# A change to a kernel

A Trainium2 kernel in raw Bass. Each change is traced through the code before it is run; then its result is given, and at the end why.

## The inputs

From the reference program:

~~~python
kernel_name = 'mk_gnn_resnorm_d4_gnn_r8_260f5a'
~~~

The reference program's inputs, by name, type and shape:

~~~text
x: float32 [1250, 512]
src: int32 [21250]
dst: int32 [21250]
edge_attr_4: float32 [21250, 4]
edge_attr_8: float32 [21250, 8]
L0_gnn_W_gat: float32 [512, 512]
L0_gnn_att_src: float32 [8, 64]
L0_gnn_att_dst: float32 [8, 64]
L0_gnn_gat_bias: float32 [512]
L0_gnn_bn_gamma: float32 [512]
L0_gnn_bn_beta: float32 [512]
L0_gnn_W_skip: float32 [512, 512]
L0_gnn_b_skip: float32 [512]
L1_gnn_W_up0: float32 [128, 128]
L1_gnn_W_up1: float32 [128, 128]
L1_gnn_W_mlp1: float32 [8, 64]
L1_gnn_W_mlp2: float32 [64, 64]
L1_gnn_W_mlp3: float32 [64, 64]
L1_gnn_W_mlp4: float32 [64, 512]
L1_gnn_W_out0: float32 [256, 128]
L1_gnn_W_out1: float32 [256, 128]
L2_gnn_W: float32 [512, 512]
L2_gnn_a: float32 [1024, 1]
L2_gnn_base_w: float32 [512, 512]
L2_gnn_spline_w: float32 [512, 512, 8]
L3_gnn_w: float32 [512, 1024]
~~~

## The kernel

This version passes the check below. Parts that the changes do not touch are left out, as marked.

~~~python
import numpy as np
import concourse.bass as bass
from concourse import mybir
from contextlib import ExitStack
N, D, E = 1250, 512, 21250
H, C = 8, 64
MUL, HID = 128, 64
NP, NB = 125, 10
KT = D // 128
EC = E // NP
GT = 4
GS = GT * 128
# ... lines 13 to 33 left out
HB = NB // 2
# ... lines 35 to 38 left out
        self.eng, self.sem, self.n, self.i, self.per, self.at = eng, sem, 0, None, 0, 0
    def link(self, ins):
        ins.then_inc(self.sem, 1)
        self.at += 1
        if self.i is None:
            self.n, self.at = self.n + self.at, 0
            self.eng.wait_ge(self.sem, self.n)
        else:
            self.eng.wait_ge(self.sem, self.i * self.per + (self.n + self.at))
# ... lines 48 to 52 left out
        self.i, self.per, self.at = i, per, 0
# ... lines 54 to 56 left out
        self.i, self.at = None, 0
def build(nc, a, out):
# ... lines 59 to 63 left out
    X = mybir.AxisListType.X
    ctx = ExitStack()
    with ctx:
        def sb(name, shape, dt=f32):
            return ctx.enter_context(nc.sbuf_tensor(name, shape, dt))
        def dram(name, shape, dt=f32):
            return nc.dram_tensor(name, shape, dt, kind="Internal").ap()
        def sem(name):
            return ctx.enter_context(nc.semaphore(name))
        recs = dram("recs", ((G + 2) * GS, RW))
        as_rows = dram("as_rows", (2 * H, N))
        uv_rows = dram("uv_rows", (2 * H, N))
# ... lines 76 to 89 left out
        ident = sb("ident", [128, 128])
# ... lines 91 to 101 left out
        arena = sb("arena", [128, ARENA])
        def at(off, shape, dt=f32):
            size = int(np.prod(shape[1:]))
            words = size if dt in (f32, f32r, i32, u32) else (size + 1) // 2
            assert off + words <= ARENA
            v = arena[:shape[0], off:off + words]
            if dt != f32:
                v = v.bitcast(dt)
            if len(shape) == 3:
                v = v.rearrange("p (a b) -> p a b", a=shape[1])
            if len(shape) == 4:
                v = v.rearrange("p (a b c) -> p a b c", a=shape[1], b=shape[2])
            return v
        PS = ctx.enter_context(nc.psum_tensor("PS", [128, 8, 512], f32))
# ... lines 116 to 135 left out
        w_gat, w_skip = at(18000, [128, KT, D]), at(20048, [128, KT, D])
        att_d = at(22096, [128, KT, 2 * H])
        wgT = at(26000, [128, KT, D])
        h_sb = at(23120, [NP, NB, D])
# ... lines 140 to 150 left out
        uv = sb("uv", [NP, NB, 2 * H])
# ... lines 152 to 169 left out
        nslot = sb("nslot", [128, 2])
        ohtmp = sb("ohtmp", [128, NP])
        cnt_ev = at(28300, [NP, 2, N], u16)
        nomask = at(13000, [NP, NB, N], bf16)
        as_b = at(2000, [NP, 2, N])
        junk = at(4600, [NP, 2, N], bf16)
        uvrow_sb = at(8000, [2 * H, N])
        UV = at(0, [NP, 2, 2, N])
        wt = at(5000, [NP, WR, N])
        OT = at(13000, [128, KT, N])
        hs = at(19300, [NP, NB, 3 * C])
        rrow = at(21400, [128, N])
        fT = at(5900, [2 * 8, 2, GS])
# ... lines 183 to 188 left out
        scl1 = sb("scl1", [128, KT])
        shf1 = sb("shf1", [128, KT])
        acc = at(0, [128, NDB * 256])
        ring = at(10240, [128, 2 * GT, D])
        xT1 = at(14336, [128, KT, N])
        xup_st = at(19500, [NP, 2, D])
# ... lines 195 to 202 left out
        gslot = sb("gslot", [128, 2, TP * RW])
        P50 = at(0, [NP, NB, N])
        UV2 = at(12500, [NP, 2, N])
# ... lines 206 to 212 stand in the diff
        junk2 = at(18800, [NP, 2, N], bf16)
        aggr = at(16600, [128, KT, N])
        rden2 = at(21700, [128, N])
        Psum = at(25500, [NP, N])
        aggT = at(0, [128, KT, N])
        basis = at(5000, [128, 2, KT * HB * NP])
        w_sp = at(12500, [128, 2, KT * D])
        sv, sa, sbb, sa2, sb2 = (at(o, [128, KT * HB * NP]) for o in (10000, 16600, 19100, 21600, 24100))
        cen = sb("cen", [128, NSPL])
        cslot = sb("cslot", [128, 2])
        w_l3 = at(0, [128, 2 * KT, D])
        cnt50 = at(4100, [NP, NB, N])
        z_sb = at(16700, [NP, NB, D])
        fin = at(21900, [NP, 2, D])
# ... lines 227 to 258 left out
        s_gelu_ok = sem("s_gelu_ok")
# ... lines 260 to 278 left out
        s_max_stage = sem("s_max_stage")
# ... lines 280 to 292 left out
        s_p_ok = sem("s_p_ok")
# ... lines 294 to 297 left out
        s_pv_done = sem("s_pv_done")
# ... lines 299 to 320 left out
        s_wt_ps = sem("s_wt_ps")
# ... lines 322 to 328 left out
        s_t_ok = sem("s_t_ok")
        s_tot_ok = sem("s_tot_ok")
        s_tpw_ps = sem("s_tpw_ps")
        s_uv2_in = sem("s_uv2_in")
        s_uv2_ok = sem("s_uv2_ok")
        s_uv_free = sem("s_uv_free")
        s_uv_in0 = sem("s_uv_in0")
        s_uv_in1 = sem("s_uv_in1")
        s_uv_ok = sem("s_uv_ok")
        s_uvrow_ok = sem("s_uvrow_ok")
        s_uvt2_ps = sem("s_uvt2_ps")
        s_uvt_ps = sem("s_uvt_ps")
# ... lines 341 to 343 left out
        s_wa_cp = sem("s_wa_cp")
        s_wdiag_zero = sem("s_wdiag_zero")
        s_w0_in = sem("s_w0_in")
# ... lines 347 to 353 stand in the diff
        s_x_in = sem("s_x_in")
        s_x_ok = sem("s_x_ok")
        s_xt1_cp = sem("s_xt1_cp")
# ... lines 357 to 376 left out
        def kview(w):
            return w.rearrange("(k p) n -> p k n", p=128)
        def bass_row(v, p):
            return v.rearrange("(a n) -> a n", a=1).to_broadcast([p, v.shape[0]])
        @block.sync
        def _(sp):
            sp.dma_start(dsti, a["dst"].rearrange("(p e) -> p e", p=NP)).then_inc(s_dst_in, 16)
# ... lines 384 to 392 left out
            sp.dma_start(w_gat, kview(a["L0_gnn_W_gat"])).then_inc(s_w0_in, 16)
            sp.dma_start(w_skip, kview(a["L0_gnn_W_skip"])).then_inc(s_w0_in, 16)
# ... lines 395 to 410 left out
            sp.wait_ge(s_scattered0, 16 * SB * (ROUNDS // 2 + 1))
            sp.wait_ge(s_scattered1, 16 * SB * (ROUNDS // 2))
# ... lines 413 to 436 stand in the diff
            sp.dma_start(w_up1, a["L1_gnn_W_up1"]).then_inc(s_w1_in, 16)
            sp.dma_start(w_m4[0:HID, :], a["L1_gnn_W_mlp4"]).then_inc(s_w1_in, 16)
            sp.dma_start(w_m4[HID:128, :], a["L1_gnn_W_mlp4"]).then_inc(s_w1_in, 16)
            sp.dma_start(w_o0, kview(a["L1_gnn_W_out0"])).then_inc(s_w1_in, 16)
            sp.dma_start(w_o1, kview(a["L1_gnn_W_out1"])).then_inc(s_w1_in, 16)
# ... lines 442 to 444 left out
            def load_h3(pair, par):
                sp.dma_start(h3[:, par, :], h3_rows[bass.ds(pair, 1), :, :].rearrange("q p n -> (q p) n"))\
                  .then_inc(s_h3_in0 if par == 0 else s_h3_in1, 16)
            def load_recs(pair, par):
                sp.dma_start(gld[:, par, :, :], recs.rearrange("(i g p t) k -> i p g (t k)", g=2, p=128, t=GT)
                             [bass.ds(pair, 1), :, :, :].rearrange("i p g k -> (i p) g k"))\
# ... lines 451 to 454 left out
            with sp.Fori(0, G // 4 - 1) as i:
# ... lines 456 to 462 left out
            for half in range(2):
                sp.wait_ge(s_sp_free, 10 * half + 1)
                sp.dma_start(w_sp[:, 0, :].rearrange("p (k n) -> p k n", k=KT), kview(a["base_wT"])).then_inc(s_wsp_in0, 16)
                with sp.Fori(0, NSPL // 2) as i:
                    for par in range(2):
                        slot = 1 - par
                        sp.wait_ge(s_sp_free, i * 2 + (9 * half + par + 2))
                        sp.dma_start(w_sp[:, slot, :].rearrange("p (k n) -> p k n", k=KT),
                                     spl[bass.ds(i * 2 + par, 1), :, :, :].rearrange("q p k n -> (q p) k n"))\
# ... lines 472 to 474 left out
            sp.dma_start(w_l3, kview(a["w_l3T"])).then_inc(s_wl3_in, 16)
# ... lines 476 to 480 left out
        def _(pool):
# ... lines 482 to 508 left out
            def scatter_round(j, sl, n_staged, n_out):
# ... lines 510 to 514 left out
                pool.tensor_copy(stage_rec[:, sl, :, :], rec[:, bass.ds(j * SB, SB), :]).then_inc(s_staged, 1)
# ... lines 516 to 537 left out
            pool.wait_ge(s_gelu_ok, 1)
# ... lines 539 to 563 left out
        def _(pe):
# ... lines 565 to 583 left out
            def uv_transposes(src, nr, done, b0):
                for b in range(NB):
                    ins = t.transpose(PS[:nr, b0 + b // 4, (b % 4) * NP:(b % 4 + 1) * NP], src[:, b, 0:nr], ident[:NP, :NP])
                ins.then_inc(done, 1)
# ... lines 588 to 617 left out
            def quad_rows(w, xt, q, bank, done):
                n0, n1 = q * 512, min(N, (q + 1) * 512)
# ... lines 620 to 623 left out
            def row_part(q):
# ... lines 625 to 627 left out
                n0, n1 = q * 512, min(N, (q + 1) * 512)
                t.matmul(PS[:2 * H, 2 + q % 2, 0:n1 - n0], sel_r[:], rows4[:, n0:n1], start=True, stop=True).then_inc(s_rows_ps, 1)
            def w_transposed(c):
                if c >= 2:
                    pe.wait_ge(s_wa_cp, c - 1)
                for k in range(KT):
                    ins = t.transpose(PS[:, 2 + c % 2, k * 128:(k + 1) * 128], w_gat[:, k, c * 128:(c + 1) * 128], ident[:])
                ins.then_inc(s_wt_ps, 1)
# ... lines 636 to 643 left out
            pe.wait_ge(s_wa_cp, KT)
# ... lines 645 to 648 left out
            ins.then_inc(s_wt_ps, 1)
            pe.wait_ge(s_order_cp, 2)
            t.matmul(PS[:NDB, 3, 0:1], gbase_e[0:1, :], ones[0:1, 0:1], start=True, stop=True).then_inc(s_gc_ps, 1)
            for j in range(ROUNDS):
# ... lines 653 to 655 left out
                if j == ROUNDS - 4:
                    pe.wait_ge(s_wa_cp, KT + 1)
# ... lines 658 to 669 left out
            pe.wait_ge(s_h_cp, HB)
# ... lines 671 to 678 left out
            def count_groups(g0, pairs):
                with pe.Fori(0, pairs) as i:
                    for par in range(2):
# ... lines 682 to 684 left out
                        for k in range(GT):
                            for q in range(3):
                                n0, n1 = q * 512, min(N, (q + 1) * 512)
# ... lines 688 to 699 left out
            for b in range(NB + HB):
# ... lines 701 to 709 left out
                if b < HB:
                    gat_block(HB + b)
                else:
                    skip_block(b - HB)
            count_groups(2 * (NB + HB), G // 2 - NB - HB)
            pe.wait_ge(s_cnt_flushed, G + 2)
            for b in range(NB):
# ... lines 717 to 719 left out
                for j in range(NB):
                    ins = t.transpose(PS[:NP, 3 * (b % 2) + j // 4, (j % 4) * NP:(j % 4 + 1) * NP],
                                      cnt_f[:, b % 2, j * NP:(j + 1) * NP], ident[:NP, :NP])
# ... lines 723 to 725 left out
            def feat_transposes(n):
                for q in range(2):
                    pe.wait_ge(s_fs_ok, n + (q + 1))
                    for k in range(GT):
                        ins = t.transpose(PS[:16, 6 + q, k * 128:(k + 1) * 128], fsl[:, q, k, :], ident[:])
# ... lines 731 to 745 left out
                for q in range(2):
                    pe.wait_ge(s_hid_ok, n3 + (4 + q + 1))
            feat_transposes(0)
# ... lines 749 to 756 stand in the diff
                for par in range(2):
                    pe.wait_ge(s_hs_ok, i * 2 + (par + 1))
                    pe.wait_ge(s_head_free, i * 2 + (par + 1))
                    for sblk in range(NB):
                        pe.wait_ge(s_p_ok, i * (2 * NB) + (par * NB + sblk + 1))
                        for q in range(3):
                            n0, n1 = q * 512, min(N, (q + 1) * 512)
                            ins = t.matmul(PS[:, 3 * par + q, 0:n1 - n0], hs[:, sblk, par * C:par * C + 2 * C],
# ... lines 765 to 770 stand in the diff
                    ins = t.transpose(PS[:NP, 6 + b % 2, k * 128:(k + 1) * 128], OT[:, k, b * NP:(b + 1) * NP], ident[:])
                ins.then_inc(s_o_ps, 1)
            def x1_transposes(b):
# ... lines 774 to 776 left out
                for k in range(4):
                    src = x_sb[:, b, 0:MUL] if k == 0 else x_sb[:, b, MUL + k - 1:D:3]
                    ins = t.transpose(PS[:, 4 + b % 2, k * 128:k * 128 + NP], src, ident[:NP, :NP])
# ... lines 780 to 790 left out
            pe.wait_ge(s_gelu_ok, 1)
# ... lines 792 to 830 left out
            with pe.Fori(0, G // 4 - 1) as i:
# ... lines 832 to 836 left out
            def x2_transposes(b):
# ... lines 838 to 840 left out
                for k in range(KT):
                    ins = t.transpose(PS[:, 6 + b % 2, k * 128:k * 128 + NP], x_sb[:, b, k * 128:(k + 1) * 128], ident[:NP, :NP])
                ins.then_inc(s_xt2_ps, 1)
            def msg_transposes(b):
                for h in range(2):
                    if b >= 2:
                        pe.wait_ge(s_mt_cp, 2 * (b - 2) + h + 1)
                    for k in range(4):
                        c0 = (4 * b + k) * 256 + h * 128
                        ins = t.transpose(PS[:, 2 * (b % 2) + h, k * 128:(k + 1) * 128], acc[:, c0:c0 + 128], ident[:])
                    ins.then_inc(s_mt_ps, 1)
            msg_transposes(0)
            for b in range(NB):
# ... lines 854 to 864 left out
                ins.then_inc(s_y1_ps, 1)
                if b >= 2:
# ... lines 867 to 873 stand in the diff
            pe.wait_ge(s_xt2_cp, NB)
            quad_rows(wa2, xT2, 2, 2, s_r4_ps)
            for q in range(3):
                n0, n1 = q * 512, min(N, (q + 1) * 512)
                pe.wait_ge(s_r4_cp, 4 + q)
                t.matmul(PS[:NP, 3 + q, 0:n1 - n0], sel_r[:, 1:2].to_broadcast([128, NP]), rows4b[:, n0:n1], start=True, stop=True)\
                    .then_inc(s_st_ps, 1)
            for b in range(NB):
                ins = t.matmul(PS[:NP, 6, b * 2:(b + 1) * 2], rows4b[:, b * NP:(b + 1) * NP], sel_r[:, 0:2], start=True, stop=True)
            ins.then_inc(s_cols2_ps, 1)
# ... lines 884 to 895 stand in the diff
                    ins = t.matmul(PS[:, b0 + q, 0:n1 - n0], w, P50[:, k, n0:n1], start=(k == 0), stop=(k == NB - 1))
                return ins
# ... lines 898 to 911 left out
            for q in range(3):
                n0, n1 = q * 512, min(N, (q + 1) * 512)
                ins = t.matmul(PS[:, q, 0:n1 - n0], ones[:NP, 0:128], Psum[:, n0:n1], start=True, stop=True)
# ... lines 915 to 919 left out
            def spline_step(slot, first, last):
                for b in range(HB):
                    for k in range(KT):
                        ins = t.matmul(PS[:NP, b, :], basis[:, slot, (k * HB + b) * NP:(k * HB + b + 1) * NP],
                                       w_sp[:, slot, k * D:(k + 1) * D], start=(first and k == 0), stop=(last and k == KT - 1),
                                       skip_group_check=True)
                ins.then_inc(s_sp_free, 1)
            for half in range(2):
                if half:
                    pe.wait_ge(s_y2_cp, HB)
# ... lines 930 to 932 left out
                with pe.Fori(0, NSPL // 2) as i:
# ... lines 934 to 973 left out
        def _(act):
            A = nc.scalar.activation
            def ln_sqrt(layer, b):
                act.wait_ge(s_ln_var, (layer - 1) * NB + b + 1)
                A(rstd[:, b:b + 1], mv[:, b, 1:2], ACT.Sqrt, bias=epsc[:NP, :]).then_inc(s_ln_sd, 1)
            def evac_T(dst, done, copied, banks, layer=0, then=None):
                if layer:
                    ln_sqrt(layer, 0)
                for b in range(NB):
# ... lines 983 to 985 left out
                    A(dst[:, :, b * NP:(b + 1) * NP],
                      PS[:, banks[b % 2], :].rearrange("p (k n) -> p k n", k=KT)[:, :, 0:NP], ACT.Copy).then_inc(copied, 1)
# ... lines 988 to 991 left out
            def evac_uv(dst, nr, b0, ok, done):
                act.wait_ge(done, 1)
                for q in range(3):
                    n0, n1 = q * 4 * NP, min(N, (q + 1) * 4 * NP)
                    ins = A(dst[:, n0:n1], PS[:nr, b0 + q, 0:n1 - n0], ACT.Copy)
                ins.then_inc(ok, 1)
# ... lines 998 to 1007 left out
            def gat_out(b):
                act.wait_ge(s_h_ps, b + 1)
                A(h_sb[:, b, :], PS[:NP, 6 + b % 2, :], ACT.Copy).then_inc(s_h_cp, 1)
            def w_transposed(c):
                act.wait_ge(s_wt_ps, c + 1)
                A(wgT[:, c, :], PS[:, 2 + c % 2, :], ACT.Copy).then_inc(s_wa_cp, 1)
            for b in range(NB):
                act.wait_ge(s_xt_ps, b + 1)
                A(xT[:, :, b * NP:(b + 1) * NP],
                  PS[:, 4 + b % 2, :].rearrange("p (k n) -> p k n", k=KT)[:, :, 0:NP], ACT.Copy).then_inc(s_xt_cp, 1)
            for c in range(KT):
                w_transposed(c)
            act.wait_ge(s_wt_ps, KT + 1)
            act.wait_ge(s_const0, 1)
            A(wa[:, :, 0:2 * H], PS[:, 2, 0:KT * 2 * H].rearrange("p (k n) -> p k n", k=KT), ACT.Copy).then_inc(s_wa_cp, 1)
            def quad_out(q, bank):
                n0, n1 = q * 512, min(N, (q + 1) * 512)
                act.wait_ge(s_r4_ps, q + 1)
                A(rows4[:, n0:n1], PS[:, bank, 0:n1 - n0], ACT.Copy).then_inc(s_r4_cp, 1)
            def rows_out(q):
                n0, n1 = q * 512, min(N, (q + 1) * 512)
                act.wait_ge(s_rows_ps, q + 1)
                A(rows16[:, n0:n1], PS[:2 * H, 2 + q % 2, 0:n1 - n0], ACT.Copy).then_inc(s_rows_cp, 1)
# ... lines 1031 to 1044 left out
            def last_onehot(par, g, n, n3):
# ... lines 1046 to 1049 left out
                A(nslot[:, par:par + 1], pslot[:, par, 2 * GT - 1:2 * GT], ACT.Copy, scale=-1.0).then_inc(s_nslot_ok, 1)
                act.wait_ge(s_nslot_ok, n3 + 1)
                A(ohtmp[:], iota_dst[:], ACT.Abs, bias=nslot[:, par:par + 1]).then_inc(s_nslot_ok, 1)
                act.wait_ge(s_nslot_ok, n3 + 2)
                A(oh_dst[:, par * GT + GT - 1, 0:NP], ohtmp[:], ACT.Relu, scale=-1.0, bias=1.0).then_inc(s_oha_ok, 1)
                act.wait_ge(s_oha_ok, n)
            def counts_out(par, n):
# ... lines 1057 to 1059 left out
                A(cnt_ev[:, par, :], psv, ACT.Copy).then_inc(s_cnt_left, 1)
# ... lines 1061 to 1067 left out
            for b in range(NB + HB):
                count_groups(2 * b, 1)
                if b == 0:
                    act.wait_ge(s_cols_ps, 1)
                    A(sc[:].rearrange("p b n -> p (b n)"), PS[:NP, 6, 0:NB * 2 * H], ACT.Copy).then_inc(s_cols_cp, 1)
                if b < HB:
                    gat_out(HB + b)
                else:
                    act.wait_ge(s_skip_ps, b - HB + 1)
                    A(x_sb[:, b - HB, :], PS[:NP, 6 + (b - HB) % 2, :], ACT.Copy).then_inc(s_skip_cp, 1)
            count_groups(2 * (NB + HB), G // 2 - 1 - NB - HB)
# ... lines 1079 to 1081 left out
            for b in range(NB):
                act.wait_ge(s_cntt_ps, b + 1)
                for q in range(3):
                    j0, j1 = 4 * q, min(NB, 4 * q + 4)
                    ins = A(cnt_s[:, j0:j1, b * NP:(b + 1) * NP],
                            PS[:NP, 3 * (b % 2) + q, 0:(j1 - j0) * NP].rearrange("p (j n) -> p j n", n=NP), ACT.Copy)
# ... lines 1088 to 1090 left out
            def feat_in(n):
                for q in range(2):
                    act.wait_ge(s_ft_ps, n + (q + 3))
                    A(fT[:, q, :], PS[:16, 6 + q, :], ACT.Copy).then_inc(s_ft_cp, 1)
            def edge_silu(n, n3, n8, ahead):
                for l in range(3):
                    if l == 2 and ahead:
                        feat_in(n + 2)
                    for q in range(2):
# ... lines 1100 to 1102 left out
                        A(hid[:, q, l, :], PS[:, 4 + q, :], ACT.Silu, scale=sc0 if l == 0 else sc1).then_inc(s_hid_ok, 1)
                for q in range(2):
                    act.wait_ge(s_hid_ok, n3 + (4 + q + 1))
                    act.dma_start(h3_rows[bass.ds(n + q, 1), :, :].rearrange("q p n -> (q p) n"), hid[:, q, 2, :])\
                       .then_inc(s_h3_out0 if q == 0 else s_h3_out1, 16)
            feat_in(0)
            with act.Fori(0, G // 4 - 1) as i:
                edge_silu(i * 2, i * 6, i * 16, True)
            edge_silu(G // 2 - 2, (G // 2 - 2) * 3, 16 * (G // 4 - 1), False)
# ... lines 1112 to 1118 stand in the diff
                pv = PS[:, 3 * par:3 * par + 3, :].rearrange("p a n -> p (a n)")[:, 0:N]
                if par == 0:
                    act.wait_ge(s_norm_ok, i + 1)
                A(rrow[num:num + C, :], pv[den:den + C, :], ACT.Copy)
                A(OT[num:num + C, bass.ds(i, 1), :].rearrange("p a n -> p (a n)"), pv[num:num + C, :], ACT.Copy)\
                    .then_inc(s_head_free, 1)
            h5 = h_sb.rearrange("p b (h c) -> p b h c", h=H)
            def next_features(h, par):
                act.wait_ge(s_pv_done, h * NB + WR)
                c0 = (1 - par) * 2 * C
                A(hs[:, :, c0:c0 + C], h5[:, :, bass.ds(h + 1, 1), :].rearrange("p b h c -> p b (h c)"), ACT.Copy)\
                    .then_inc(s_hs_ok, 1)
            def act_head(h, par, before, fill):
                for sblk in range(NB):
                    act.wait_ge(s_t_ok, h * NB + (sblk + 1))
                    A(wt[:, sblk % WR, :], wt[:, sblk % WR, :], ACT.Exp, bias=c2[:, par, sblk:sblk + 1]).then_inc(s_e_ok, 1)
# ... lines 1135 to 1138 left out
            for par in range(2):
                A(hs[:, :, par * 2 * C:par * 2 * C + C], h5[:, :, par, :], ACT.Copy).then_inc(s_hs_ok, 1)
            act_head(0, 0, None, False)
            with act.Fori(0, H // 2 - 1) as i:
                act_head(i * 2 + 1, 1, (i * 2, i, 0), True)
                act_head(i * 2 + 2, 0, (i * 2 + 1, i, 1), True)
            act_head(H - 1, 1, (H - 2, H // 2 - 1, 0), False)
            evac_head(H - 1, H // 2 - 1, 1)
# ... lines 1147 to 1155 stand in the diff
                    act.wait_ge(s_xup_out0 if b % 2 == 0 else s_xup_out1, 16 * (b // 2))
                A(xup_st[:, b % 2, :], PS[:NP, 2 + b % 2, :], ACT.Copy, scale=float(MUL) ** -0.5).then_inc(s_xup_cp, 1)
            evac_T(xT1, s_xt1_ps, s_xt1_cp, (4, 5), 1, xup_out)
            act.wait_ge(s_w1_in, 16 * 6)
            A(w_o0[:, 1, :], w_o0[:, 1, :], ACT.Copy, scale=3.0 ** -0.5).then_inc(s_wo_ok, 1)
            def x2_in(b):
                act.wait_ge(s_xt2_ps, b + 1)
                A(xT2[:, :, b * NP:(b + 1) * NP],
                  PS[:, 6 + b % 2, :].rearrange("p (k n) -> p k n", k=KT)[:, :, 0:NP], ACT.Copy).then_inc(s_xt2_cp, 1)
            m5 = msgT.rearrange("p (h j) (b n) -> p h j b n", h=2, n=DB)
            def msg_in(b):
                for h in range(2):
                    act.wait_ge(s_mt_ps, 2 * b + h + 1)
                    A(m5[:, h, :, 4 * b:4 * b + 4, :].rearrange("p j b n -> p b j n"),
                      PS[:, 2 * (b % 2) + h, :].rearrange("p (b j n) -> p b j n", b=4, n=DB), ACT.Copy).then_inc(s_mt_cp, 1)
# ... lines 1171 to 1179 left out
            for q in range(3):
                n0, n1 = q * 512, min(N, (q + 1) * 512)
                act.wait_ge(s_r4_ps, 4 + q)
                A(rows4b[:, n0:n1], PS[:, q, 0:n1 - n0], ACT.Copy).then_inc(s_r4_cp, 1)
            for q in range(3):
                n0, n1 = q * 512, min(N, (q + 1) * 512)
                act.wait_ge(s_st_ps, q + 1)
# ... lines 1187 to 1197 stand in the diff
                    act.wait_ge(s_p2_ok, k - 1)
                A(e2[:, k % 2, :], t2[:, k % 2, :], ACT.Exp, bias=c2[:, 0, k:k + 1]).then_inc(s_e2_ok, 1)
            for b0, f, done in ((0, 0, 1), (3, 1, 2), (3, 2, 4), (0, 3, 5)):
                act.wait_ge(s_l2_agg, done)
                A(aggr[:, f, :], PS[:, b0:b0 + 3, :].rearrange("p a n -> p (a n)")[:, 0:N], ACT.Copy).then_inc(s_l2_cp, 1)
            HW = HB * NP
            for half in range(2):
                av = aggT[:, :, half * HW:(half + 1) * HW]
# ... lines 1206 to 1209 left out
                A(as3(basis[:, 0, :]), av, ACT.Silu).then_inc(s_silu_ok, 1)
                with act.Fori(0, NSPL // 2) as i:
                    for par in range(2):
                        act.wait_ge(s_cslot_ok, i * 2 + (8 * half + par + 1))
                        A(as3(sv), av, ACT.Abs, scale=KAPPA / STEP, bias=cslot[:, par:par + 1]).then_inc(s_sv_ok, 1)
# ... lines 1215 to 1218 left out
            def z_out(b):
                act.wait_ge(s_z_ps, b + 1)
                A(z_sb[:, b, :], PS[:NP, 5 + b % 2, :], ACT.Copy).then_inc(s_z_cp, 1)
# ... lines 1222 to 1225 left out
        def _(dve):
# ... lines 1227 to 1263 left out
            v.tensor_tensor(tot_e[:, 1:NDB], cum_e[:, 1:NDB, EC - 1], cum_e[:, 0:NDB - 1, EC - 1], ALU.subtract).then_inc(s_tot_ok, 1)
# ... lines 1265 to 1336 left out
            dve.sem_inc(s_cnt_flushed, 2)
            dve.sem_inc(s_cnt_ps, 2)
            dve.sem_inc(s_cnt_left, 2)
            dve.sem_inc(s_h3_out0, 16)
            dve.sem_inc(s_h3_out1, 16)
            dve.sem_inc(s_ft_ps, 2)
# ... lines 1343 to 1387 left out
            def self_loops(op):
                for b in range(NB):
                    d = cnt_s[:, b, b * NP:(b + 1) * NP]
                    ins = v.tensor_tensor(d, d, ident[:NP, :NP], op)
                link(ins)
            self_loops(ALU.add)
            dve.sem_inc(s_asb_free, 2)
            dve.sem_inc(s_max_stage, 1)
            with dve.Fori(0, H // 2) as i:
                ch.enter(i, 2 * NB)
                for par in range(2):
                    dve.wait_ge(s_asb_in0 if par == 0 else s_asb_in1, i * 16 + 16)
                    for b in range(NB):
                        dve.nop(nofuse=True)
                        (link if b == NB - 1 else ch.trail)(
                             v.tensor_tensor_reduce(out=junk[:, b % 2, :], in0=nomask[:, b, :], in1=as_b[:, par, :], scale=1.0,
                                                    scalar=NEG, op0=ALU.add, op1=ALU.max, accum_out=mx1[:, b:b + 1]))
                    v.tensor_copy(mxh[:, bass.ds(i * 2 + par, 1), :].rearrange("p a b -> p (a b)"), mx1[:]).then_inc(s_asb_free, 1)
# ... lines 1406 to 1408 left out
            dve.sem_inc(s_max_stage, 1)
            def softmax_terms(nh, center, neigh, mxv, guard):
# ... lines 1411 to 1413 left out
                link(v.scalar_tensor_tensor(mt, mt, SLOPE, mt, ALU.mult, ALU.max))
                link(v.tensor_tensor(uv[:, :, 0:nh], center, mt3, ALU.subtract))
                link(v.scalar_tensor_tensor(uv[:, :, nh:2 * nh], center, SLOPE, mt3, ALU.mult, ALU.subtract))
                v.tensor_scalar(sc8[:, 0:nh, :], neigh, 1.0 - SLOPE, None, ALU.mult)
                link(v.tensor_scalar(sc2[:, 0:nh, :], neigh, SLOPE, None, ALU.mult))
# ... lines 1419 to 1421 left out
            dve.sem_inc(s_uv_ok, 1)
            dve.sem_inc(s_uv_free, 2)
# ... lines 1424 to 1435 stand in the diff
                v.scalar_tensor_tensor(dst, e, 1.0, cm, ALU.min, ALU.mult).then_inc(ok, 1)
            def first_step(h, i, par, sblk):
                if sblk == 0:
                    v.tensor_copy(c8[:, par, :], sc8[:, bass.ds(h, 1), :].rearrange("p a b -> p (a b)"))
                    link(v.tensor_copy(c2[:, par, :], sc2[:, bass.ds(h, 1), :].rearrange("p a b -> p (a b)")))
                    dve.wait_ge(s_uv_in0 if par == 0 else s_uv_in1, i * 32 + 32)
                dve.wait_ge(s_pv_done, h * NB + (sblk + 1))
                t_tile(wt[:, sblk % WR, :], UV[:, par, 0, :], UV[:, par, 1, :], c8[:, par, sblk:sblk + 1], s_t_ok)
            def recip(i):
# ... lines 1445 to 1447 left out
                o_i = OT[:, bass.ds(i, 1), :].rearrange("p a n -> p (a n)")
                v.tensor_tensor(o_i, o_i, rrow, ALU.mult).then_inc(s_norm_ok, 1)
            def dve_head(h, i, par, last=False, rec=None):
                for sblk in range(NB):
# ... lines 1452 to 1456 left out
                    p_tile(wt[:, sblk % WR, :], wt[:, sblk % WR, :], cnt_s[:, sblk, :], s_p_ok)
                    if sblk + LEAD == NB:
                        dve.wait_ge(s_t_ok, h * NB + NB)
                        dve.sem_inc(s_uv_free, 1)
# ... lines 1461 to 1465 left out
            with dve.Fori(0, H // 2 - 1) as i:
# ... lines 1467 to 1471 left out
            def bn_part(k):
                for q in range(5):
                    ins = v.bn_stats(bst1[:, k, q, :], OT[:, k, q * (N // 5):(q + 1) * (N // 5)])
                return ins
# ... lines 1476 to 1485 stand in the diff
                ins = v.bn_aggr(mv1[:, k, :], bst1[:, k, :, :].rearrange("p q n -> p (q n)"))
            ins.then_inc(s_var_ok, 1)
            dve.wait_ge(s_bnsd_ok, 1)
            link(v.reciprocal(scl1[:], scl1[:]))
            link(v.tensor_tensor(scl1[:], scl1[:], bnp[:, 1, :], ALU.mult))
            link(v.tensor_tensor(shf1[:], mv1[:, :, 0], bnp[:, 0, :], ALU.add))
            link(v.tensor_tensor(shf1[:], bnp[:, 0, :], shf1[:], ALU.subtract))
            link(v.tensor_tensor(shf1[:], shf1[:], scl1[:], ALU.mult))
            v.tensor_tensor(shf1[:], shf1[:], bnp[:, 2, :], ALU.add).then_inc(s_bn_ok, 1)
# ... lines 1495 to 1497 left out
            def layernorm(layer, add, had=0):
                n0 = (layer - 1) * NB
                for b in range(NB + 1):
# ... lines 1501 to 1503 left out
                    if b >= 1:
                        dve.wait_ge(s_ln_sd, n0 + b)
                        link(v.reciprocal(rstd[:, b - 1:b], rstd[:, b - 1:b]))
                        v.tensor_scalar(x_sb[:, b - 1, :], x_sb[:, b - 1, :], mv[:, b - 1, 0:1], rstd[:, b - 1:b],
                                        ALU.subtract, ALU.mult).then_inc(s_x_ok, 1)
                dve.wait_ge(s_x_ok, n0 + NB)
# ... lines 1510 to 1516 left out
            dve.sem_inc(s_prod_ok, TP)
            dve.sem_inc(s_scat_done, 4)
            dve.sem_inc(s_gsum_ok, 4)
            def slot_of(m):
                return (m % 2) * GT + m // 2
            def products(m, par, n, n_pair, n_gath):
# ... lines 1523 to 1536 left out
                v.tensor_tensor(pr[:, :, 1:4, :], w[:, 1:4:2, :].unsqueeze(2).to_broadcast([128, 2, 3, MUL]),
                                xg[:, 1:4, :].unsqueeze(1).to_broadcast([128, 2, 3, MUL]), ALU.mult).then_inc(s_prod_ok, 1)
# ... lines 1539 to 1544 left out
            def two_groups(i, par, last=False):
                for m in range(TP):
                    if m % 4 == 0:
                        word = dve.value_load(gpk[0:1, m // 4, bass.ds(i * 2 + par, 1)], min_val=0, max_val=64 ** 4 - 1)
# ... lines 1549 to 1555 left out
            with dve.Fori(0, G // 4 - 1) as i:
# ... lines 1557 to 1561 left out
            dve.sem_inc(s_acc_done, 1)
            oscale = SILU2 * HID ** -0.5 * (2 * MUL) ** -0.5 / 10.0
            def add2(b):
                dve.wait_ge(s_y1_ps, b + 1)
                v.scalar_tensor_tensor(x_sb[:, b, 0:MUL], PS[:NP, 4 + b % 2, 0:MUL], oscale, x_sb[:, b, 0:MUL], ALU.mult, ALU.add)
                xv = x_sb[:, b, MUL:D].rearrange("p (u m) -> p m u", m=3)
                v.scalar_tensor_tensor(xv, PS[:NP, 4 + b % 2, MUL:D].rearrange("p (m u) -> p m u", m=3), oscale, xv,
                                       ALU.mult, ALU.add).then_inc(s_y1_cp, 1)
                dve.wait_ge(s_y1_cp, b + 1)
            layernorm(2, add2)
            link(v.tensor_scalar(nomask2, cnt_s[:], 0.0, NEG, ALU.is_equal, ALU.mult))
            dve.wait_ge(s_st_ok, 3)
            for b in range(NB):
                (link if b in (0, NB - 1) else ch.trail)(
                     v.tensor_tensor_reduce(out=junk2[:, b % 2, :], in0=nomask2[:, b, :], in1=st_b, scale=1.0, scalar=NEG,
                                            op0=ALU.add, op1=ALU.max, accum_out=mx1[:, b:b + 1]))
            link(v.scalar_tensor_tensor(mx1[:], mx1[:], 0.5 * NEG, mx1[:], ALU.is_gt, ALU.mult))
            dve.wait_ge(s_cols2_cp, 1)
            softmax_terms(1, sc[:, :, 0:1], sc[:, :, 1:2].rearrange("p b h -> p h b"), mx1[:].unsqueeze(2), True)
            v.tensor_copy(c8[:, 0, :], sc8[:, 0, :])
# ... lines 1582 to 1588 stand in the diff
                    dve.wait_ge(s_psum_ok, j - 1)
                v.tensor_tensor(Psum, P50[:, 0, :] if j == 1 else Psum, P50[:, j, :], ALU.add).then_inc(s_psum_ok, 1)
            for k in range(NB + 1):
                if k < NB:
                    t_tile(t2[:, k % 2, :], UV2[:, 0, :], UV2[:, 1, :], c8[:, 0, k:k + 1], s_t2_ok)
# ... lines 1594 to 1599 left out
            link(v.tensor_reduce(deg[:], cd, X, ALU.add))
            link(v.tensor_scalar(cen[:], cen[:], -KAPPA, KAPPA * (1.0 + 1.0 / STEP), ALU.mult, ALU.add))
# ... lines 1602 to 1608 left out
            for half in range(2):
                cols = slice(half * HB * NP, (half + 1) * HB * NP)
                v.tensor_tensor(aggT[:, :, cols], aggr[:, :, cols],
                                rden2[:, cols].unsqueeze(1).to_broadcast([128, KT, HB * NP]), ALU.mult).then_inc(s_aggT_ok, 1)
            dve.wait_ge(s_aggT_ok, 2)
            for half in range(2):
                with dve.Fori(0, NSPL // 2) as i:
                    ch.enter(i, 4)
                    for par in range(2):
                        slot = 1 - par
                        v.tensor_copy(cslot[:, par:par + 1], cen[:, bass.ds(i * 2 + par, 1)]).then_inc(s_cslot_ok, 1)
                        dve.wait_ge(s_sv_ok, i * 2 + (8 * half + par + 1))
                        v.tensor_scalar(sa, sv, 2 * KAPPA, 2 * KAPPA, ALU.min, ALU.subtract).then_inc(s_sa_ok, 1)
                        v.tensor_scalar(sbb, sv, KAPPA, KAPPA, ALU.min, ALU.subtract).then_inc(s_sa_ok, 1)
                        dve.wait_ge(s_sq2_ok, i * 4 + (16 * half + 2 * par + 1))
                        link(v.tensor_tensor(sa2, sa2, sa, ALU.mult))
                        dve.wait_ge(s_sq2_ok, i * 4 + (16 * half + 2 * par + 2))
                        link(v.tensor_tensor(sb2, sb2, sbb, ALU.mult))
                        dve.wait_ge(s_sp_free, i * 2 + (9 * half + par + 2))
                        v.scalar_tensor_tensor(basis[:, slot, :], sb2, 4.0, sa2, ALU.mult, ALU.subtract).then_inc(s_basis_ok, 1)
                ch.leave(NSPL // 2)
                dve.wait_ge(s_sp_free, 9 * half + 11)
                if half == 0:
                    for b in range(HB):
                        v.tensor_tensor(x_sb[:, b, :], x_sb[:, b, :], PS[:NP, b, :], ALU.add).then_inc(s_y2_cp, 1)
                    dve.wait_ge(s_y2_cp, HB)
                    for b in range(HB):
                        ln_stats(b)
            def add3(b):
                v.tensor_tensor(x_sb[:, b, :], x_sb[:, b, :], PS[:NP, b - HB, :], ALU.add).then_inc(s_y2_cp, 1)
# ... lines 1639 to 1642 left out
            def add4(b):
                dve.wait_ge(s_y3_ps, b + 1)
                v.tensor_scalar(fin[:, b % 2, :], PS[:NP, b % 2, :], deg[:, b:b + 1], None, ALU.mult).then_inc(s_fin_ok, 1)
# ... lines 1646 to 1677 left out
~~~

## The check

Each version is built for the chip and then run in the instruction-level simulator with its race detector on. The run must end, and the outputs must be finite and agree with the reference within bounds. A version can fail by a data race, a semaphore race, a deadlock, NaN or inf, wrong values, a read of memory that it has not written, or a refusal by the build. The simulator fills memory that was never written with NaN and refuses most reads of bytes that still belong to an earlier tile. The race detector takes semaphore waits and drains, with what follows from them, as order. Queue order serves between TensorE's matmuls and transposes, except in the row-tile case below; on another engine it does not order a compute instruction's write after an earlier compute instruction's read, whatever the distance. It also counts as data races, when nothing orders them, two engines on one PSUM bank and 32-partition quadrant, reads included; two matmuls from different row tiles of one tiling mode into one bank and quadrant; and two Pool instructions in which different Q7 cores both read or both write the same 16 partitions, the cores being counted from each operand's start partition. A wait on an engine's compute instruction covers its earlier compute instructions. Most reads of SBUF or PSUM bytes last written under another tensor's name are refused, padding included.

## Change 1, to the kernel above

~~~diff
--- before.py
+++ after.py
@@ -206,7 +206,9 @@
         t2, e2 = at(15000, [NP, 2, N]), at(17500, [NP, 2, N])
         wa2 = sb("wa2", [128, KT, 32])
         rows4b = at(0, [128, N])
-        w_l2, a_b, tmp2 = at(13000, [128, KT, D]), at(15048, [128, 2, D]), at(16072, [128, D])
+        w_l2a, w_l2b = at(0, [128, 3, D]), at(7000, [128, D])
+        w2T = at(9300, [128, KT, D])
+        a2r, a2 = sb("a2r", [2 * KT, 128]), sb("a2", [128, 2, KT])
         xT2 = at(20480, [128, KT, N])
         st_b = at(10800, [NP, N])
         nomask2 = at(12100, [NP, NB, N], bf16)
@@ -347,7 +349,6 @@
         s_wl2_in = sem("s_wl2_in")
         s_wl3_in = sem("s_wl3_in")
         s_small_in = sem("s_small_in")
-        s_wa2_ok = sem("s_wa2_ok")
         s_r4_cp = sem("s_r4_cp")
         s_wsp_in0 = sem("s_wsp_in0")
         s_wsp_in1 = sem("s_wsp_in1")
@@ -413,24 +414,26 @@
             sp.dma_start(rec_sb[:], recs.rearrange("(g p t) k -> p g (t k)", p=128, t=GT)).then_inc(s_recs_in, 16)
             sp.wait_ge(s_rows_out, 16)
             sp.wait_ge(s_max_stage, 1)
+            wl2 = kview(a["L2_gnn_W"])
+            sp.dma_start(w_l2a, wl2[:, 0:3, :]).then_inc(s_wl2_in, 16)
+            sp.dma_start(w_l2b, wl2[:, 3, :]).then_inc(s_wl2_in, 16)
+            sp.dma_start(a2r[:], a["L2_gnn_a"].rearrange("(r p) k -> r (p k)", p=128)).then_inc(s_wl2_in, 16)
             with sp.Fori(0, H // 2) as i:
                 for par in range(2):
                     sp.wait_ge(s_asb_free, i * 2 + (par + 1))
                     sp.dma_start(as_b[:, par, :], as_rows[bass.ds(i * 2 + par, 1), :].to_broadcast([NP, N]))\
                       .then_inc(s_asb_in0 if par == 0 else s_asb_in1, 16)
-            sp.wait_ge(s_max_stage, 2)
-            sp.dma_start(w_l2, kview(a["L2_gnn_W"])).then_inc(s_wl2_in, 16)
-            av = a["L2_gnn_a"].rearrange("(q n) k -> q (n k)", q=2)
-            for q in range(2):
-                sp.dma_start(a_b[:, q, :], av[q:q + 1, :].to_broadcast([128, D])).then_inc(s_wl2_in, 16)
             sp.wait_ge(s_uvrow_ok, 1)
             sp.dma_start(uv_rows, uvrow_sb).then_inc(s_rows_out, 16)
             sp.wait_ge(s_rows_out, 32)
-            with sp.Fori(0, H // 2) as i:
+            sp.wait_ge(s_uv_free, 2)
+            for q in range(2):
+                sp.dma_start(UV[:, 1, q, :], uv_rows[1 + q * H:2 + q * H, :].to_broadcast([NP, N])).then_inc(s_uv_in1, 16)
+            with sp.Fori(0, H // 2 - 1) as i:
                 for par in range(2):
-                    sp.wait_ge(s_uv_free, i * 2 + (par + 1))
+                    sp.wait_ge(s_uv_free, i * 2 + (par + 3))
                     for q in range(2):
-                        sp.dma_start(UV[:, par, q, :], uv_rows[bass.ds(i * 2 + (par + q * H), 1), :].to_broadcast([NP, N]))\
+                        sp.dma_start(UV[:, par, q, :], uv_rows[bass.ds(i * 2 + (par + 2 + q * H), 1), :].to_broadcast([NP, N]))\
                           .then_inc(s_uv_in0 if par == 0 else s_uv_in1, 16)
             sp.wait_ge(s_norm_ok, H // 2 + 1)
             sp.dma_start(w_up0, a["L1_gnn_W_up0"]).then_inc(s_w1_in, 16)
@@ -749,8 +752,33 @@
             with pe.Fori(0, G // 4 - 1) as i:
                 edge_layers(i * 2, i * 6, True)
             edge_layers(G // 2 - 2, (G // 2 - 2) * 3, False)
+            pe.wait_ge(s_wl2_in, 48)
+            t.transpose(PS[:, 6, 0:2 * KT], a2r[:], ident[:2 * KT, :2 * KT]).then_inc(s_wt_ps, 1)
+            for c in range(KT):
+                if c >= 2:
+                    pe.wait_ge(s_wa_cp, KT + c + 1)
+                for k in range(KT):
+                    wk = w_l2a[:, k, c * 128:(c + 1) * 128] if k < 3 else w_l2b[:, c * 128:(c + 1) * 128]
+                    ins = t.transpose(PS[:, 2 + c % 2, k * 128:(k + 1) * 128], wk, ident[:])
+                ins.then_inc(s_wt_ps, 1)
+            pe.wait_ge(s_wa_cp, 2 * KT + 2)
+            for m in range(KT):
+                for c in range(KT):
+                    ins = t.matmul(PS[:, 2, m * 2:(m + 1) * 2], w2T[:, c, m * 128:(m + 1) * 128], a2[:, :, c],
+                                   start=(c == 0), stop=(c == KT - 1))
+            ins.then_inc(s_wt_ps, 1)
+            def row_products(q, col):
+                for b in range(NB):
+                    ins = t.matmul(PS[:NP, 3 * q + b // 4, (b % 4) * NP:(b % 4 + 1) * NP],
+                                   uv[:, b, col:col + 1].to_broadcast([NP, NP]), ident[:NP, :NP], start=True, stop=True)
+                    if b % 4 == 3 or b == NB - 1:
+                        ins.then_inc(s_uvt2_ps, 1)
             pe.wait_ge(s_uv_ok, 1)
-            uv_transposes(uv, 2 * H, s_uvt_ps, 0)
+            pe.wait_ge(s_wa_cp, 2 * KT + 3)
+            for q in range(2):
+                row_products(q, q * H)
+            pe.wait_ge(s_uv2_in, 6)
+            uv_transposes(uv, 2 * H, s_uvt_ps, 5)
             pe.wait_ge(s_uvrow_ok, 1)
             pe.wait_ge(s_hs1_ok, 1)
             with pe.Fori(0, H // 2) as i:
@@ -765,6 +793,8 @@
                                            wt[:, sblk % WR, n0:n1], start=(sblk == 0), stop=(sblk == NB - 1))
                         ins.then_inc(s_pv_done, 1)
             def back(b):
+                if b == HB:
+                    pe.wait_ge(s_gelu_ok, 2)
                 if b >= 2:
                     pe.wait_ge(s_o_cp, b - 1)
                 for k in range(KT):
@@ -867,7 +897,6 @@
                     x2_transposes(b - 2)
             for b in range(NB - 2, NB):
                 x2_transposes(b)
-            pe.wait_ge(s_wa2_ok, 1)
             pe.wait_ge(s_xt2_cp, NB - 1)
             quad_rows(wa2, xT2, 0, 0, s_r4_ps)
             quad_rows(wa2, xT2, 1, 1, s_r4_ps)
@@ -884,12 +913,8 @@
             pe.wait_ge(s_uv2_ok, 1)
             pe.wait_ge(s_st_ok, 3)
             for q in range(2):
-                for b in range(NB):
-                    ins = t.matmul(PS[:NP, 3 * q + b // 4, (b % 4) * NP:(b % 4 + 1) * NP],
-                                   uv[:, b, q:q + 1].to_broadcast([NP, NP]), ident[:NP, :NP], start=True, stop=True)
-                    if b % 4 == 3 or b == NB - 1:
-                        ins.then_inc(s_uvt2_ps, 1)
-            pe.wait_ge(s_uv2_in, 6)
+                row_products(q, q)
+            pe.wait_ge(s_uv2_in, 12)
             def agg_part(w, b0, k):
                 for q in range(3):
                     n0, n1 = q * 512, min(N, (q + 1) * 512)
@@ -1112,7 +1137,21 @@
             act.wait_ge(s_h3_out0, 16 * (G // 4 + 1))
             act.wait_ge(s_h3_out1, 16 * (G // 4 + 1))
             act.sem_inc(s_mlp_done, 2)
-            evac_uv(uvrow_sb, 2 * H, 0, s_uvrow_ok, s_uvt_ps)
+            act.wait_ge(s_wt_ps, KT + 2)
+            A(a2[:].rearrange("p q t -> p (q t)"), PS[:, 6, 0:2 * KT], ACT.Copy).then_inc(s_wa_cp, 1)
+            for c in range(KT):
+                act.wait_ge(s_wt_ps, KT + c + 3)
+                A(w2T[:, c, :], PS[:, 2 + c % 2, :], ACT.Copy).then_inc(s_wa_cp, 1)
+            act.wait_ge(s_wt_ps, 2 * KT + 3)
+            A(wa2[:, :, 0:2], PS[:, 2, 0:KT * 2].rearrange("p (k n) -> p k n", k=KT), ACT.Copy).then_inc(s_wa_cp, 1)
+            def rows_in(dst, n):
+                for q in range(2):
+                    for c in range(3):
+                        n0, n1 = c * 4 * NP, min(N, (c + 1) * 4 * NP)
+                        act.wait_ge(s_uvt2_ps, n + 3 * q + c + 1)
+                        A(dst[:, q, n0:n1], PS[:NP, 3 * q + c, 0:n1 - n0], ACT.Copy).then_inc(s_uv2_in, 1)
+            rows_in(UV[:, 0, :, :], 0)
+            evac_uv(uvrow_sb, 2 * H, 5, s_uvrow_ok, s_uvt_ps)
             def evac_head(h, i, par):
                 act.wait_ge(s_pv_done, h * NB + (NB + WR))
                 num, den = par * C, C - par * C
@@ -1147,9 +1186,11 @@
             act.wait_ge(s_var_ok, 1)
             A(scl1[:], mv1[:, :, 1], ACT.Sqrt, bias=epsc[:, :]).then_inc(s_bnsd_ok, 1)
             act.wait_ge(s_bn_ok, 1)
-            for k in range(KT):
-                ins = A(OT[:, k, :], OT[:, k, :], ACT.Gelu, scale=scl1[:, k:k + 1], bias=shf1[:, k:k + 1])
-            ins.then_inc(s_gelu_ok, 1)
+            for n0 in (0, N // 2):
+                for k in range(KT):
+                    o_k = OT[:, k, n0:n0 + N // 2]
+                    ins = A(o_k, o_k, ACT.Gelu, scale=scl1[:, k:k + 1], bias=shf1[:, k:k + 1])
+                ins.then_inc(s_gelu_ok, 1)
             def xup_out(b):
                 act.wait_ge(s_xup_ps, b + 1)
                 if b >= 2:
@@ -1187,11 +1228,7 @@
                 A(st_b[:, n0:n1], PS[:NP, 3 + q, 0:n1 - n0], ACT.Copy).then_inc(s_st_ok, 1)
             act.wait_ge(s_cols2_ps, 1)
             A(sc[:, :, 0:2], PS[:NP, 6, 0:NB * 2].rearrange("p (b n) -> p b n", n=2), ACT.Copy).then_inc(s_cols2_cp, 1)
-            for q in range(2):
-                for c in range(3):
-                    n0, n1 = c * 4 * NP, min(N, (c + 1) * 4 * NP)
-                    act.wait_ge(s_uvt2_ps, 3 * q + c + 1)
-                    A(UV2[:, q, n0:n1], PS[:NP, 3 * q + c, 0:n1 - n0], ACT.Copy).then_inc(s_uv2_in, 1)
+            rows_in(UV2, 6)
             for k in range(NB):
                 act.wait_ge(s_t2_ok, k + 1)
                 if k >= 2:
@@ -1424,12 +1461,8 @@
             dve.sem_inc(s_head_free, 2)
             dve.sem_inc(s_norm_ok, 1)
             dve.sem_inc(s_pv_done, WR)
-            dve.wait_ge(s_wl2_in, 48)
-            for k in range(KT):
-                for q in range(2):
-                    link(v.tensor_tensor(tmp2, w_l2[:, k, :], a_b[:, q, :], ALU.mult))
-                    link(v.tensor_reduce(wa2[:, k, q:q + 1], tmp2, X, ALU.add))
-            dve.sem_inc(s_wa2_ok, 1)
+            dve.wait_ge(s_uv2_in, 6)
+            dve.sem_inc(s_uv_in0, 32)
             def t_tile(dst, U, V, cc, ok):
                 v.scalar_tensor_tensor(dst, U, cc, V, ALU.add, ALU.max).then_inc(ok, 1)
             def p_tile(dst, e, cm, ok):
@@ -1476,10 +1509,10 @@
             dve.wait_ge(s_norm_ok, H // 2)
             for k in range(KT - 1):
                 bn_part(k)
+            dve.wait_ge(s_p_ok, H * NB)
+            self_loops(ALU.subtract)
             recip(H // 2 - 1)
-            dve.wait_ge(s_p_ok, H * NB)
             dve.wait_ge(s_norm_ok, H // 2 + 1)
-            self_loops(ALU.subtract)
             dve.wait_ge(s_small_in, 16 * 9)
             link(bn_part(KT - 1))
             for k in range(KT):
@@ -1582,7 +1615,7 @@
             link(v.tensor_copy(c2[:, 0, :], sc2[:, 0, :]))
             dve.sem_inc(s_uv2_ok, 1)
             dve.sem_inc(s_sp_free, 2)
-            dve.wait_ge(s_uv2_in, 6)
+            dve.wait_ge(s_uv2_in, 12)
             def add_tile(j):
                 dve.wait_ge(s_p2_ok, j + 1)
                 if j >= 2:
~~~

### Trace

1. Hunks in order.
 - Arena: `w_l2`, `a_b`, `tmp2` go. `w_l2a` takes words 0–1536, `w_l2b` 7000–7512, `w2T` 9300–11348; `a2r` and `a2` are new tensors.
 - `s_wa2_ok` is removed.
 - SP: W2 and a2 loads move ahead of the `as_b` loop. The UV loop shrinks to three trips plus one load of head 1.
 - PE: W2 transposes and wa2 matmuls (banks 6, 2, 3), `row_products` (banks 0–5), `uv_transposes` now on banks 5–7; `back` waits `s_gelu_ok` 2 at b == HB.
 - PE: the wa2 wait is dropped, and the later `s_uv2_in` wait becomes 12.
 - ACT: copies of a2, w2T, wa2; `rows_in(UV[:, 0])`; `evac_uv` from bank 5; Gelu in two halves; `rows_in(UV2, 6)`.
 - DVE: wa2 arithmetic replaced by `wait_ge(s_uv2_in, 6)` and `sem_inc(s_uv_in0, 32)`; `self_loops(subtract)` ahead of `recip`; a later wait becomes 12.

2. W2 counts, KT = 4. `s_wt_ps` stands at KT+1 = 5. The a2r transpose gives 6, four block transposes 7–10, the last matmul 11. ACT waits 6, then `KT + c + 3` = 7–10, then 11. `s_wa_cp` stands at 5: a2 gives 6, w2T 7–10, wa2 11. PE waits 7 at c=2 and 8 at c=3 (banks 2 and 3 read out), 10 before the matmuls, 11 before the row products. All agree.

3. Values of wa2. `a2r` row r = q*4+t holds a[q, t*128+p]; transposed by an 8×8 identity it is [128, 8], viewed as (q t). `w2T[:, c, m*128:...]` has the column of block c on partitions and the rows of block m on the free axis. The product with `a2[:, :, c]`, summed over c, is W·a for row block m, as the removed DVE code gave. Each group starts after the previous one finished, so `start` clearing the bank's bits harms nothing: the Trainium skill's PSUM page says bits are cleared, not data.

4. PSUM banks. Do `row_products` meet a reader? PE has waited for `s_wa_cp` 11, which covers earlier ACT reads. q=0 fills banks 0, 1, 2, signalled at b=3, 7, 9; q=1 fills 3, 4, 5. ACT waits 1–6 and reads only finished banks. `pe.wait_ge(s_uv2_in, 6)` frees bank 5 before the transposes to 5–7; bank 6's a2 read is also over. `s_uvrow_ok` precedes the head matmuls on banks 0–5. Closed.

5. Row contents. Columns 0 and H of `uv` are head 0's two rows, so `UV[:, 0]` is right. SP loads rows 1 and 9 for head 1. The loop at i=0 waits `s_uv_free` 3 and 4 and loads heads 2 and 3; at i=2 it waits 7 and 8 and loads heads 6 and 7. The initial 2 plus one per head meets this. `s_uv_in0` is 32 from DVE for head 0; the first DMA increment comes after `s_uv_free` 3, which DVE raises later. No ambiguous wait.

6. Overwriting of the new operands. `w_l2a` and `w_l2b` are read by PE transposes before the row products; ACT writes `UV[:, 0]` (0–2500) after `s_uvt2_ps`. `as_b` (2000–4500) is finished before `s_uv_ok`. DVE writes `wt` (from 5000) after `s_uv2_in` 6, which follows PE's reads of `w_l2b` and `w2T`. `fT` ends at 6924. Whether an unprinted arena view occupies 7000–7512 during the edge phase cannot be seen.

7. What did the old `s_uv_in0` wait also order? `uvrow_sb = at(8000, [2 * H, N])` occupies words 8000–9250 on 16 partitions. `wt = at(5000, [NP, WR, N])` has slots at 5000, 6250, 7500, 8750 and so on. Slot 2 is 7500–8750 and overlaps `uvrow_sb`; slot 3 overlaps too. In the passing code DVE's head 0 waited for `s_uv_in0` ≥ 32, met by DMAs that SP issued only after `sp.wait_ge(s_rows_out, 32)`, that is, after the store `sp.dma_start(uv_rows, uvrow_sb)` had read `uvrow_sb`.

8. Now DVE runs `dve.wait_ge(s_uv2_in, 6)` and raises `s_uv_in0` itself. `s_uv2_in` 6 comes from `rows_in`, which ACT issues before `evac_uv(uvrow_sb, ...)`. At that moment `uvrow_sb` is not yet written, let alone stored. Do other waits hold slot 2 back?
 - `first_step` at sblk=2 waits `s_pv_done` ≥ 3. `dve.sem_inc(s_pv_done, WR)` supplies WR, so with WR ≥ 3 it passes at once.
 - A tile beyond LEAD may come after an `s_e_ok` wait in the left-out lines. That orders it after ACT's Exp, and so perhaps after `evac_uv`, but not after SP's DMA.
 - PE's head matmuls wait only `s_uvrow_ok`, which ACT raises before the store finishes.
 - `s_uv_in1`, which does follow the store, is first waited for at head 1.
So the DMA read of `uvrow_sb` and DVE's write of `wt` slot 2 in head 0 are unordered; a small LEAD does not help.

9. The value of WR is left out. WR = 2 would end `wt` at 7500 and avoid the overlap. The code has a lead of LEAD tiles separate from a ring of WR slots shared by DVE, ACT and PE, and space up to `OT` at 13000 holds six slots. The printed lines point to WR of 3 or more, without proving it.

10. Gelu split. N//2 = 625 = HB·NP. `back(0..4)` read columns below 625 after count 1; `back(5)` waits 2. Pool's `wait_ge(s_gelu_ok, 1)` now passes before the second half. Could Pool then write OT? PE's `back` read OT after the same count in the passing version, so such a write would need another wait. Closed.

11. DVE reorder. `self_loops` waits `s_p_ok` H*NB before changing `cnt_s`; its printed readers are DVE tiles. `recip` still precedes the wait for `s_norm_ok` 5 and `bn_part(KT - 1)`. Equal link counts. Closed.

12. Later counts: `rows_in(UV2, 6)` waits 7–12, and PE and DVE wait 12. wa2 is ordered for PE by its wait of 11. No deadlock: head 0 needed PE's post-MLP work before as well.

13. Weighing: arithmetic, counts and banks hold. The fault is the removed transitive order between the `uvrow_sb` store and the `wt` ring, met in head 0 on every schedule if WR ≥ 3. The forecast is a data race in SBUF.

Verdict before the run: it fails with a data race (chance of passing: 17 in 100).

### Result

The version failed with a data race.

~~~text
RaceCondition: Single-core race (core 0)
WRITE(arena) without proper synchronization with prior op WRITE(arena) which is DVE instruction #1261, but this WRITE is only synchronized with DVE instructions through #1256.
Prior Instruction I-6645 : DVE TensorScalarPtr wait:S[s_pv_done]>=3 out=[dt.float32@arena_set+7500:[[29550, 125], [1, 1250]]] in=[dt.float32@arena_set:[[29550, 125], [1, 1250]], dt.float32@c8_set+2:[[20, 125], [1, 1]], dt.float32@arena_set+1250:[[29550, 125], [1, 1250]]] op0=AluOpType.add reverse0=False op1=AluOpType.max reverse1=False apply_transpose=False is_tensor_scalar_addr=False is_scalar_tensor_tensor=True is_tensor_tensor_scan=False negate_second_output=False  update:S[s_t_ok]++1
Current Instruction I-4976 : ACT Activation wait:S[s_uvt_ps]>=1 out=[dt.float32@arena_set+8000:[[29550, 16], [1, 500]]] in=[dt.float32@PS_set+2560:[[4096, 16], [1, 500]], 0, 1, 0] func=ActivationFunctionType.Copy 
~~~

## Trying a fix

Steps 7 and 8 found it: I-6645 is DVE's `wt` slot 2 at 7500, passing `s_pv_done` 3; I-4976 is ACT's `uvrow_sb` at 8000. Moving `uvrow_sb` to 15000, inside the freed W2 operands and first reused by `OT` from head 2, removes the overlap yet keeps the early start.

~~~diff
--- before.py
+++ after.py
@@ -174,5 +174,5 @@
         as_b = at(2000, [NP, 2, N])
         junk = at(4600, [NP, 2, N], bf16)
-        uvrow_sb = at(8000, [2 * H, N])
+        uvrow_sb = at(15000, [2 * H, N])
         UV = at(0, [NP, 2, 2, N])
         wt = at(5000, [NP, WR, N])
~~~

Words 15000–16250 held `a_b` and `tmp2` before, so nothing else likely lives there. `s_uvt_ps` follows `s_uv_ok`, hence the `nomask` reads. `OT[:, 1]` is written only after head 2's products, which follow `s_uv_in1` and so the store. No count changes. The remaining risk is another order that head 0's old load wait supplied in unprinted lines, or a hidden fault in the W2 placement. Chance of passing: 77 in 100.

The patched version passed the check.

The run confirms that moving `uvrow_sb` closes the reported race; the patched version was not run on a chip. This cures the fault and gives up no part of the change. The forecast names only `a_b` and `tmp2`, but 15000–15048 was the end of `w_l2`. "Likely" there guesses at left-out arena views. Waiting for `s_uv_in1` 32 before slot 2 would also do, but would tie head 0 to the load of head 1, which the change set out to avoid. Step 10's `Pool` accesses remain unproven.

## Why change 1 failed

The check takes waits, with what follows from them, as order. Before the change, head 0's DMA wait carried ACT's copy and the store to DVE through SP's earlier waits; the locally raised count carries neither.

A chip could be harmed: the Trainium skill's overview calls unsynced access by independent engines a real hazard, and either writer could destroy the other's t tile or uv rows. Not run.

The trace in hindsight. The forecast was right, and steps 7 and 8 decided it. Step 8 concluded on the DMA store against DVE's write. The reported pair is ACT's `evac_uv` write against that DVE write, which step 8 touched with "not yet written". The store pair is likely a race too, unreported; the move removes both. The result settles step 9: a tile for `s_pv_done` 3 at 7500 means WR is at least 3. Step 10 closed on Pool's unprinted accesses, and step 6 left one overlap open; the patched version shows no reported fault in either. One clause of step 8 is too strong: PE's head matmuls do not wait only for `s_uvrow_ok`, since the printed lines also wait for `s_hs1_ok`, `s_hs_ok`, `s_head_free` and `s_p_ok`. DVE's third tile waits for none of PE's head matmuls, so the conclusion stands.

To carry over. When a wait on a DMA is replaced by a locally raised semaphore, list every buffer that the old chain protected through its earlier links, and check each against the arena ranges that the released engine reads or writes next.
